# A change to a kernel

A Trainium2 kernel in raw Bass. Each change is traced through the code before it is run; then its result is given, and at the end why.

## The inputs

The reference program's inputs, by name, type and shape:

~~~text
x: float32 [1, 128, 512]
ctx_2048: float32 [1, 12544, 512]
L0_xattn_ln_w: float32 [512]
L0_xattn_ln_b: float32 [512]
L0_xattn_wq: float32 [2048, 512]
L0_xattn_wq_scale: float32 []
L0_xattn_q_in_scale: float32 [512]
L0_xattn_wqx: float32 [2048, 512]
L0_xattn_wqx_scale: float32 []
L0_xattn_qx_in_scale: float32 [512]
L0_xattn_wk: float32 [1024, 512]
L0_xattn_wk_scale: float32 []
L0_xattn_k_in_scale: float32 [512]
L0_xattn_wv: float32 [1024, 512]
L0_xattn_wv_scale: float32 []
L0_xattn_v_in_scale: float32 [512]
L0_xattn_w_kv_x: float32 [2048, 512]
L0_xattn_qln_w: float32 [128]
L0_xattn_qln_b: float32 [128]
L0_xattn_kln_w: float32 [128]
L0_xattn_kln_b: float32 [128]
L0_xattn_qxln_w: float32 [128]
L0_xattn_qxln_b: float32 [128]
L0_xattn_kxln_w: float32 [128]
L0_xattn_kxln_b: float32 [128]
L0_xattn_wproj: float32 [512, 4096]
L0_xattn_proj_w_scale: float32 []
L0_xattn_proj_in_scale: float32 []
L0_xattn_proj_smooth: float32 [4096]
L0_attn_ln_g: float32 [512]
L0_attn_ln_b: float32 [512]
L0_attn_Wq: float32 [512, 512]
L0_attn_bq: float32 [512]
L0_attn_Wk: float32 [512, 512]
L0_attn_bk: float32 [512]
L0_attn_Wv: float32 [512, 512]
L0_attn_bv: float32 [512]
L0_attn_Wo: float32 [512, 512]
L0_attn_bo: float32 [512]
L0_ffn_wg: float32 [32, 512]
L0_ffn_w1: float32 [32, 512, 192]
L0_ffn_v1: float32 [32, 512, 192]
L0_ffn_w2: float32 [32, 192, 512]
~~~

## The kernel

This version passes the check below. Parts that the changes do not touch are left out, as marked.

~~~python
from contextlib import ExitStack
import concourse.bass as bass
from concourse import mybir
ALU = mybir.AluOpType
ACT = mybir.ActivationFunctionType
AX = mybir.AxisListType.X
F32 = mybir.dt.float32
F16 = mybir.dt.float16
BF16 = mybir.dt.bfloat16
I32 = mybir.dt.int32
P = 128
T = 128
C = 512
NC = C // P
D = 128
NH = 16
G = 8
HPG = NH // G
S_CTX = 12544
TILES = 7
BLK = TILES * P
NBLK = S_CTX // BLK
HALF = BLK // 2
EPS = 1e-5
FP8_MAX = 448.0
W_UP = 256.0
V_UP = 16.0
Q_UP = 16.0
P_UP = 4096.0
UNITS = [(0, 1), (2, 3), (4, 5), (6,)]
TURNS = [(0, 4), (4, 7)]
SH = 16
SD = C // SH
E = 32
K_TOP = 8
F = 192
SLOTS = 8
BIG = 1e30
COLS = {}
_at = 0
for _name, _n in (("q_in", NC), ("qx_in", NC), ("k_in", NC), ("v_in", NC), ("smooth", 2 * NH),
                  ("ln_w", NC), ("ln_b", NC), ("qln_w", 1), ("qln_b", 1), ("kln_w", 1), ("kln_b", 1),
                  ("qxln_w", 1), ("qxln_b", 1), ("kxln_w", 1), ("kxln_b", 1),
                  ("ln_g2", NC), ("ln_b2", NC), ("bq", NC), ("bk", NC)):
    COLS[_name] = (_at, _at + _n)
    _at += _n
# ... lines 47 to 52 stand in the diff
        def sem(name):
            if name not in named:
                named[name] = ctx.enter_context(nc.semaphore(name))
            return named[name]
# ... lines 57 to 59 left out
        class Place:
            def __init__(self, at):
                self.at = at
            def put(self, name, shape, dt):
                n = size[dt]
                for k in shape[1:]:
                    n *= k
                t = nc.alloc_sbuf_tensor_at(name, shape, dt, offset=self.at)
                self.at += (n + 31) // 32 * 32
                assert self.at <= limit, (name, self.at, limit)
                return t
        small = Place((base0 + 31) // 32 * 32)
        ident = small.put("ident", [P, P], F32)
        causal = small.put("causal", [P, P], F32)
        cols = small.put("cols", [P, N_COLS], F32)
        rcp_in = small.put("rcp_in", [P, 4 * NC + 2 * NH], F32)
        rows = small.put("rows", [P, ROWS], F32)
        neghalf = small.put("neghalf", [P, NH], F32)
        stat = small.put("stat", [P, NH, 6], F32)
        mv = small.put("mv", [P, NH, 2], F32)
        vare = small.put("vare", [P, NH], F32)
        rstd = small.put("rstd", [P, NH], F32)
        mx = small.put("mx", [P, NH], F32)
        nmx = small.put("nmx", [P, NH], F32)
        den = small.put("den", [P, NH], F32)
        rden = small.put("rden", [P, NH], F32)
        pscale = small.put("pscale", [P, 1], F32)
        kstat = small.put("kstat", [P, 2, 2, 6], F32)
        kmv = small.put("kmv", [P, 2, 2, 2], F32)
# ... lines 89 to 94 stand in the diff
        alpha = small.put("alpha", [P, NH], F32)
        rsum = small.put("rsum", [P, NH], F32)
        lsum = small.put("lsum", [P, NH], F32)
# ... lines 98 to 102 left out
        b0 = slot_x.at
        pb = Place(b0)
        wq_s = pb.put("wq_s", [P, NC, NH * D], F32)
        wk_s = pb.put("wk_s", [P, NC, G * D], F32)
# ... lines 107 to 117 stand in the diff
        pb = Place(b0)
        slots_b = [expert_slot(pb, k) for k in range(3, 9)]
        assert pb.at <= b1
        m0 = b1
        pm = Place(m0)
        coreq = pm.put("coreq", [P, NH, T], F32)
        w_hl = pm.put("w_hl", [P, 2, NC, G, 2 * D], F16)
        ctx_s = pm.put("ctx_s", [P, NC, BLK], F32)
# ... lines 126 to 151 stand in the diff
        slots_a = [expert_slot(Place(m0 + NH * T * 4 + 32768), 0)]
        pd = Place(m1 + (2 * NC * BLK * 2 + 2 * BLK * 4 + 4 * BLK * 2 + 8 * BLK * 2))
        a_xn = pd.put("a_xn", [P, C], F32)
# ... lines 155 to 174 left out
        ps = ctx.enter_context(nc.psum_tensor("ps", [P, 8, 512], F32))
        KV, TT, SS, OO = 0, 2, 5, 7
        def col(name, k=0):
            return cols[:, COLS[name][0] + k:COLS[name][0] + k + 1]
        def scalar(name):
            k = 2 * C + SCALARS.index(name)
            return rows[:, k:k + 1]
# ... lines 182 to 184 left out
            return (b, g + k) if g + k < G else (b + 1, g + k - G)
        block = ctx.enter_context(nc.Block())
        @block.sync
# ... lines 188 to 205 stand in the diff
                sp.dma_start(ctx_s[:, :, :], ctx_view[:, :, bass.ds(b * BLK + BLK, BLK)]).then_inc(sem("ctx_in"), 16)
            def load_expert(slot, e):
                w13, wa, wb = slots[slot]
                s = sem(f"expert_in{slot}")
                sp.dma_start(w13[:, :, :], w1v1[e].rearrange("(c p) f -> p c f", p=P)).then_inc(s, 16)
                sp.dma_start(wa[:, :], w2[e][0:P, :]).then_inc(s, 16)
                sp.dma_start(wb[0:F - P, :], w2[e][P:F, :]).then_inc(s, 16)
            sp.wait_ge(sem("kv_mm"), NBLK * G * len(UNITS))
            for k, w in enumerate((Wq, Wk, Wv, Wo)):
                sp.dma_start(sw[k][:, :, :], w.rearrange("(c p) n -> p c n", p=P)).then_inc(sem(f"sw{k}_in"), 16)
            load_expert(0, 0)
            sp.wait_ge(sem("o_done"), NBLK * NH + 1)
            sp.dma_start(wg_s[:, :, :], wgT.rearrange("(c p) n -> p c n", p=P)).then_inc(sem("wg_in"), 16)
            sp.wait_ge(sem("proj_mm"), 1)
# ... lines 220 to 231 left out
            sp.dma_start(out, xs[:, :]).then_inc(sem("out_done"), 16)
            sp.wait_ge(sem("out_done"), 16)
        @block.tensor
        def _(pe):
            def transposes(dst_bank, src, n, signal, group=4):
                for k in range(n):
                    mm = pe.transpose(ps[:, dst_bank + k // group, (k % group) * P:(k % group + 1) * P], src(k), ident[:, :])
                    if k % group == group - 1 or k == n - 1:
                        mm.then_inc(sem(signal), 1)
            def project(bank, xT, w, n_blocks, signal):
                for n in range(n_blocks):
                    for c in range(NC):
                        mm = pe.matmul(ps[:, bank + n, :], xT[:, c, :], w[:, c, n * 512:(n + 1) * 512],
                                       start=(c == 0), stop=(c == NC - 1))
                    mm.then_inc(sem(signal), 1)
            pe.wait_ge(sem("ident"), 1)
# ... lines 248 to 288 stand in the diff
                first = isinstance(b, int) and b == 0 and g == 0 and u < 2
                if not first:
                    pe.wait_ge(sem("k_norm"), count(b, g, 4, u - 1))
                for i, t in enumerate(UNITS[u]):
                    o = ps[:, KV + u % 2, i * 2 * D:(i + 1) * 2 * D]
                    for c in range(NC):
                        for xp, wp in ((0, 0), (0, 1), (1, 0)):
# ... lines 296 to 308 stand in the diff
                if h == 0:
                    pe.wait_ge(sem("k_lo"), count(b, g, 2, 2))
                else:
                    pe.wait_ge(sem("probs"), count(b, g, 2, 1))
                for qp, kp in ((0, 0), (0, 1), (1, 0)):
                    for half in range(2):
                        mm = pe.matmul(ps[:, SS + half, 0:HALF], qx_hl[:, qp, head, :],
                                       khT[:, g % 2, kp, half * HALF:(half + 1) * HALF],
                                       start=(qp + kp == 0), stop=(qp == 1), skip_group_check=True)
                mm.then_inc(sem("scores_mm"), 1)
            def p_turn(b, g, h, keys_turned):
                pe.wait_ge(sem("probs"), count(b, g, 2, h + 1))
                for j, (t0, t1) in enumerate(TURNS):
                    bank = TT + (2 * h + j) % 3
                    if keys_turned and h != j:
                        pe.wait_ge(sem("k_full"), count(b, g + 1, 2, h + 1))
# ... lines 325 to 333 left out
                pe.wait_ge(sem("o_done"), count(b, g, 2, h + 1))
# ... lines 335 to 359 left out
                    mm.then_inc(sem("proj_mm"), 1)
            def step(b, g, last):
# ... lines 362 to 383 left out
                if ahead > 3:
                    kv_unit(*on(b, g, 3), 0)
                if ahead > 2:
                    if last and g:
# ... lines 388 to 405 stand in the diff
            for g in range(G):
                step(NBLK - 1, g, True)
            out_project(2 * NH - HPG - projected[0])
# ... lines 409 to 414 left out
            for k, (w, signal) in enumerate(((0, "a_QT_mm"), (1, "a_KT_mm"))):
# ... lines 416 to 420 left out
                mm.then_inc(sem(signal), 1)
# ... lines 422 to 455 left out
            with pe.Fori(0, E // SLOTS) as it:
# ... lines 457 to 464 left out
                def turn(k):
# ... lines 466 to 469 left out
                    pe.transpose(ps[0:F - P, 4 + k % 2, T:2 * T], hid[:, k % 2, P:F], ident[:, :]).then_inc(sem("hid_turn_mm"), 1)
# ... lines 471 to 481 left out
                    if k:
                        down(k - 1)
# ... lines 484 to 540 stand in the diff
                    if not first:
                        act.wait_ge(sem("k_lo"), count(b, g, 2, j - 1))
                    act.activation(kfull[:, t0 * P:t1 * P], src, ACT.Identity, bias=col("kxln_b"),
                                   scale=col("kxln_w")).then_inc(sem("k_full"), 1)
            def exps(b, g, h):
                head = g * HPG + h
                act.wait_ge(sem("nm_new"), count(b, g, 2, h + 1))
                act.activation(pr[:, h, :].rearrange("p (a n) -> p a n", a=2), ps[:, SS:SS + 2, 0:HALF], ACT.Exp,
                               bias=nm_new[:, head:head + 1], scale=1.0 / Q_UP,
                               accum_out=rsum[:, head:head + 1]).then_inc(sem("probs"), 1)
                act.activation(alpha[:, head:head + 1], nm_old[:, head:head + 1], ACT.Exp, bias=nm_new[:, head:head + 1],
                               scale=-1.0).then_inc(sem("alpha"), 1)
# ... lines 553 to 557 left out
            def step(b, g, last):
# ... lines 559 to 578 left out
                    exps(*on(b, g, 1), 0)
                if ahead > 3:
# ... lines 581 to 595 stand in the diff
            for g in range(G):
                step(NBLK - 1, g, True)
            for k in range(SH):
                act.wait_ge(sem("a_nmax"), k // 4 + 1)
                act.activation(a_P[:, k // 4, k % 4, :], a_P[:, k // 4, k % 4, :], ACT.Exp, bias=nmx[:, k:k + 1],
                               accum_out=den[:, k:k + 1]).then_inc(sem("a_probs"), 1)
# ... lines 602 to 606 left out
            act.activation(gate[:, :], ps[:, 1, 0:E], ACT.Exp, bias=nmx[:, 0:1], accum_out=den[:, 0:1]).then_inc(sem("e_exp"), 1)
# ... lines 608 to 614 left out
        def _(pool):
            links = [0]
            def link(ins):
                links[0] += 1
                ins.then_inc(sem("pool_link"), 1)
                pool.wait_ge(sem("pool_link"), links[0])
            link(pool.memset(ident[:, :], 0.0))
            pool.affine_select(out=ident[:, :], in_=ident[:, :], compare_op=ALU.not_equal, fill=1.0, base=0,
                               pattern=[[-1, P]], channel_multiplier=1).then_inc(sem("ident"), 1)
# ... lines 624 to 628 left out
            def rstds(tag, n):
                pool.wait_ge(sem(f"var_{tag}"), 1)
                link(pool.tensor_scalar(vare[:, 0:n], mv[:, 0:n, 1], EPS, 1.0, ALU.add, ALU.mult))
# ... lines 632 to 645 stand in the diff
                pool.tensor_tensor(kvar[:, u % 2, 0:n], kmv[:, u % 2, 0:n, 1], k_eps[:, 0:n], ALU.add)\
                    .then_inc(sem("k_vare"), 1)
                pool.wait_ge(sem("k_vare"), count(b, g, 4, u + 1))
                pool.tensor_tensor(krstd[:, u % 2, 0:n], kvar[:, u % 2, 0:n], neghalf[:, 0:n], ALU.pow).then_inc(sem("k_rstd"), 1)
            def k_low(b, g):
                for j, (t0, t1) in enumerate(TURNS):
                    sl = slice(t0 * P, t1 * P)
                    pool.wait_ge(sem("k_full"), count(b, g, 2, j + 1))
                    pool.tensor_tensor(khT[:, g % 2, 1, sl], kfull[:, sl], khT[:, g % 2, 0, sl], ALU.subtract)\
                        .then_inc(sem("k_lo"), 1)
            def step(b, g, last):
# ... lines 657 to 662 left out
                if ahead > 2:
                    for u in range(1, len(UNITS)):
                        k_rstd(*on(b, g, 2), u)
                        split(u)
                if ahead > 3:
# ... lines 668 to 679 stand in the diff
                for g in range(G):
                    step(b, g, False)
# ... lines 682 to 686 left out
        def _(dve):
            links = [0]
            def link(ins):
                links[0] += 1
                ins.then_inc(sem("dve_link"), 1)
                dve.wait_ge(sem("dve_link"), links[0])
            def norm_row(tag, dst, src, signal=None):
                link(dve.bn_stats(stat[:, 0, :], src))
                dve.bn_aggr(mv[:, 0, :], stat[:, 0, :]).then_inc(sem(f"var_{tag}"), 1)
                dve.wait_ge(sem(f"var_{tag}"), 1)
                dve.wait_ge(sem(f"rstd_{tag}"), 1)
                ins = dve.tensor_scalar(dst, src, mv[:, 0, 0:1], rstd[:, 0:1], ALU.subtract, ALU.mult)
                if signal:
# ... lines 700 to 717 stand in the diff
                link(dve.tensor_scalar(y_c_, y_c_, 2.0 ** -6, 1.5 * 2.0 ** 20, ALU.max, ALU.mult))
                link(dve.tensor_tensor(y_f_, y_f_, y_c_, ALU.add))
                return dve.tensor_tensor(y_f_, y_f_, y_c_, ALU.subtract)
# ... lines 721 to 724 left out
            link(dve.reciprocal(rcp_in[:, :], cols[:, 0:4 * NC + 2 * NH]))
            dve.wait_ge(sem("xnT_mm"), 1)
# ... lines 727 to 784 stand in the diff
                dve.wait_ge(sem("v_hi"), count(b, g, 4, u + 1))
                for i in range(n):
                    ins = dve.bn_stats(kstat[:, u % 2, i, :], bank[:, i * 2 * D:i * 2 * D + D])
                ins.then_inc(sem("k_stat"), 1)
                dve.wait_ge(sem("k_stat"), count(b, g, 4, u + 1))
                dve.scalar_tensor_tensor(
# ... lines 791 to 793 left out
                    op0=ALU.mult, op1=ALU.subtract).then_inc(sem("v_lo"), 1)
                for i in range(n):
                    ins = dve.bn_aggr(kmv[:, u % 2, i, :], kstat[:, u % 2, i, :])
                ins.then_inc(sem("k_var"), 1)
            def unit_norm(b, g, u):
                dve.wait_ge(sem("k_rstd"), count(b, g, 4, u + 1))
                dve.wait_ge(sem("k_var"), count(b, g, 4, u + 1))
                for i, t in enumerate(UNITS[u]):
                    ins = dve.tensor_scalar(kn[:, g % 2, t * P:(t + 1) * P], ps[:, KV + u % 2, i * 2 * D:i * 2 * D + D],
                                            kmv[:, u % 2, i, 0:1], krstd[:, u % 2, i:i + 1], ALU.subtract, ALU.mult)
                ins.then_inc(sem("k_norm"), 1)
# ... lines 805 to 828 left out
                dve.tensor_tensor(acc[:, head, :], ps[:, OO, D:2 * D], acc[:, head, :], ALU.add).then_inc(sem("o_done"), 1)
# ... lines 830 to 850 left out
            def step(b, g, last):
# ... lines 852 to 874 left out
                if ahead > 3:
                    unit_out(*on(b, g, 3), 0)
# ... lines 877 to 889 stand in the diff
            for g in range(G):
                step(NBLK - 1, g, True)
# ... lines 892 to 895 left out
            dve.wait_ge(sem("proj_mm"), 1)
# ... lines 897 to 903 left out
            for k, (dst, mm, bias) in enumerate(((a_QT, "a_QT", "bq"), (a_KT, "a_KT", "bk"))):
                dve.wait_ge(sem(mm + "_mm"), 1)
# ... lines 906 to 983 left out
    cols = np.concatenate([columns(parts[n]) for n in COLS], axis=1)
    scalars = [a[xa + n].reshape(1) for n in ("wq_scale", "wqx_scale", "wk_scale", "wv_scale", "proj_w_scale", "proj_in_scale")]
    rows = np.concatenate([a["L0_attn_bv"], a["L0_attn_bo"], *scalars])
# ... lines 987 to 1000 left out
~~~

## The check

Each version is built for the chip and then run in the instruction-level simulator with its race detector on. The run must end, and the outputs must be finite and agree with the reference within bounds. A version can fail by a data race, a semaphore race, a deadlock, NaN or inf, wrong values, a read of memory that it has not written, or a refusal by the build. The simulator fills memory that was never written with NaN and refuses most reads of bytes that still belong to an earlier tile.

## Change 1, to the kernel above

~~~diff
--- before.py
+++ after.py
@@ -47,6 +47,10 @@
 N_COLS = _at
 SCALARS = ("wq", "wqx", "wk", "wv", "proj_w", "proj_in")
 ROWS = 2 * C + len(SCALARS)
+LN_AT = {"qx": 0, "k": NH, "q": NH + G}
+N_LN = 2 * NH + G
+PIECES = (1, 2, 3, 0)
+LO_DVE = 3
 def build(nc, x, ctxT, wqT, wqxT, wkT, wvT, wkvT, wprojT, cols_in, rows_in, Wq, Wk, Wv, Wo, wgT, w1v1, w2, out):
     with ExitStack() as ctx:
         named = {}
@@ -89,6 +93,16 @@
         kvar = small.put("kvar", [P, 2, 2], F32)
         krstd = small.put("krstd", [P, 2, 2], F32)
         bmax = small.put("bmax", [P, NH], F32)
+        head_stat = small.put("head_stat", [P, N_LN, 6], F32)
+        head_mv = small.put("head_mv", [P, N_LN, 2], F32)
+        head_var = small.put("head_var", [P, N_LN], F32)
+        head_rstd = small.put("head_rstd", [P, N_LN], F32)
+        head_mul = small.put("head_mul", [P, N_LN], F32)
+        head_neg = small.put("head_neg", [P, N_LN], F32)
+        head_add = small.put("head_add", [P, N_LN], F32)
+        wscale2 = small.put("wscale2", [P, len(SCALARS)], F32)
+        wscale_neg = small.put("wscale_neg", [P, len(SCALARS)], F32)
+        qx_affine = small.put("qx_affine", [P, 2], F32)
         k_eps = small.put("k_eps", [P, 2], F32)
         nm_new = small.put("nm_new", [P, NH], F32)
         nm_old = small.put("nm_old", [P, NH], F32)
@@ -107,11 +121,12 @@
         wv_s = pb.put("wv_s", [P, NC, G * D], F32)
         b1 = pb.at
         pb = Place(b0)
-        k_sb = pb.put("k_sb", [P, G * D], F32)
-        v_sb = pb.put("v_sb", [P, G * D], F32)
-        khatT = pb.put("khatT", [P, G * D], F32)
+        qT = pb.put("qT", [P, NH, T], F32)
         probs = pb.put("probs", [P, NH, T], F32)
         probsT = pb.put("probsT", [P, NH, T], F32)
+        cq_c = pb.put("cq_c", [P, NH, T], F32)
+        cq_bf = Place(b0).put("cq_bf", [P, NH, T], BF16)
+        cq_f = Place(b0 + NH * T * 4).put("cq_f", [P, NH, T], F32)
         pb = Place(b0 + NC * NH * D * 4)
         wkv_s = pb.put("wkv_s", [P, NC, 2 * G * D], F32)
         wproj_s = Place(b0).put("wproj_s", [P, 2 * NH, C], F32)
@@ -126,26 +141,33 @@
         qx_hl = pm.put("qx_hl", [P, 2, NH, T], F16)
         m1 = pm.at
         ctx_hl = pm.put("ctx_hl", [P, 2, NC, BLK], F16)
+        m_kn = pm.at
         kn = pm.put("kn", [P, 2, BLK], F32)
         khT = pm.put("khT", [P, 2, 2, BLK], F16)
         vhl = pm.put("vhl", [P, 4, 2, BLK], F16)
         kfull = pm.put("kfull", [P, BLK], F32)
+        m_pr = pm.at
         pr = pm.put("pr", [P, 2, BLK], F32)
         prT = pm.put("prT", [P, 2, 2, BLK], F16)
         acc = pm.put("acc", [P, NH, D], F32)
         z_f = pm.put("z_f", [P, HPG, T], F32)
         z_c = pm.put("z_c", [P, HPG, T], F32)
         z_bf = pm.put("z_bf", [P, HPG, T], BF16)
-        pa = Place(m1)
-        wqx_s = pa.put("wqx_s", [P, NC, NH * D], F32)
+        wqx_s = Place(m0 + NH * T * 4).put("wqx_s", [P, NC, NH * D], F32)
+        pa = Place(m_kn)
+        xn = pa.put("xn", [P, C], F32)
+        lnT = pa.put("lnT", [P, NC, T], F32)
         y_bf = pa.put("y_bf", [P, 4 * NC, T], BF16)
         y_f = pa.put("y_f", [P, 4 * NC, T], F32)
-        y_c = pa.put("y_c", [P, 4 * NC, T], F32)
+        qx_sb = pa.put("qx_sb", [P, NH, D], F32)
+        k_sb = pa.put("k_sb", [P, G, D], F32)
+        assert pa.at <= m_pr
+        qx_full = y_f
+        pa = Place(m_pr)
         q_sb = pa.put("q_sb", [P, NH, D], F32)
-        qT = pa.put("qT", [P, NH, T], F32)
-        xq = y_c
-        lnT = pa.put("lnT", [P, NC, T], F32)
-        xn = pa.put("xn", [P, C], F32)
+        v_sb = pa.put("v_sb", [P, G * D], F32)
+        khatT = pa.put("khatT", [P, G * D], F32)
+        xq = pa.put("xq", [P, 4 * NC, T], F32)
         pd = Place(m0 + NH * T * 4)
         sw = [pd.put(f"sw{k}", [P, NC, C], F32) for k in range(4)]
         assert pd.at <= m0 + NH * T * 4 + 32768
@@ -188,18 +210,21 @@
         def _(sp):
             sp.dma_start(xs[:, :], x).then_inc(sem("x_in"), 16)
             sp.dma_start(cols[:, :], cols_in).then_inc(sem("cols_in"), 16)
+            sp.dma_start(wqx_s[:, :, :], wqxT.rearrange("(c p) n -> p c n", p=P)).then_inc(sem("wqx_in"), 16)
             sp.dma_start(rows[:, :], rows_in.partition_broadcast(P)).then_inc(sem("rows_in"), 16)
             sp.dma_start(wk_s[:, :, :], wkT.rearrange("(c p) n -> p c n", p=P)).then_inc(sem("wk_in"), 16)
             sp.dma_start(wv_s[:, :, :], wvT.rearrange("(c p) n -> p c n", p=P)).then_inc(sem("wv_in"), 16)
-            sp.dma_start(wq_s[:, :, :], wqT.rearrange("(c p) n -> p c n", p=P)).then_inc(sem("wq_in"), 16)
-            sp.dma_start(wqx_s[:, :, :], wqxT.rearrange("(c p) n -> p c n", p=P)).then_inc(sem("wqx_in"), 16)
             ctx_view = ctxT.rearrange("(c p) t -> p c t", p=P)
             sp.dma_start(ctx_s[:, :, :], ctx_view[:, :, 0:BLK]).then_inc(sem("ctx_in"), 16)
+            sp.dma_start(wq_s[:, :, :], wqT.rearrange("(c p) n -> p c n", p=P)).then_inc(sem("wq_in"), 16)
             sp.wait_ge(sem("kproj_mm"), 2)
             sp.wait_ge(sem("vproj_mm"), 2)
-            sp.dma_start(wkv_s[:, :, :], wkvT.rearrange("(c p) n -> p c n", p=P)).then_inc(sem("wkv_in"), 16)
-            sp.wait_ge(sem("own_pv_mm"), 4)
-            sp.wait_ge(sem("wkv_lo"), NC)
+            for half in range(2):
+                n = slice(half * G * D, (half + 1) * G * D)
+                sp.dma_start(wkv_s[:, :, n], wkvT.rearrange("(c p) n -> p c n", p=P)[:, :, n]).then_inc(sem(f"wkv_in{half}"), 16)
+            sp.wait_ge(sem("coreq"), 1)
+            sp.wait_ge(sem("wkv_lo_dve"), LO_DVE)
+            sp.wait_ge(sem("wkv_lo_pool"), G - LO_DVE)
             sp.dma_start(wproj_s[:, :, :], wprojT.rearrange("(c p) n -> p c n", p=P)).then_inc(sem("wproj_in"), 16)
             with sp.Fori(0, NBLK - 1) as b:
                 sp.wait_ge(sem("ctx_split"), b * TILES + TILES)
@@ -248,41 +273,55 @@
             pe.wait_ge(sem("xn2"), 1)
             transposes(0, lambda k: xn[:, k * P:(k + 1) * P], NC, "xnT_mm")
             pe.wait_ge(sem("xq"), 1)
+            pe.wait_ge(sem("wqx_in"), 16)
+            project(4, xq[:, NC:2 * NC, :], wqx_s, 4, "qxproj_mm")
+            pe.wait_ge(sem("xq"), 2)
             pe.wait_ge(sem("wk_in"), 16)
             project(0, xq[:, 2 * NC:3 * NC, :], wk_s, 2, "kproj_mm")
+            pe.wait_ge(sem("xq"), 3)
             pe.wait_ge(sem("wv_in"), 16)
             project(2, xq[:, 3 * NC:4 * NC, :], wv_s, 2, "vproj_mm")
+            pe.wait_ge(sem("qx_hat"), 4)
+            transposes(4, lambda k: qx_sb[:, k, :], NH, "qxhatT_mm")
+            pe.wait_ge(sem("k_hat"), 2)
+            transposes(0, lambda k: k_sb[:, k, :], G, "khatT_mm")
+            pe.wait_ge(sem("xq"), 4)
             pe.wait_ge(sem("wq_in"), 16)
+            pe.wait_ge(sem("qxhatT"), 4)
             project(4, xq[:, 0:NC, :], wq_s, 4, "qproj_mm")
-            pe.wait_ge(sem("k_sb"), 2)
-            pe.wait_ge(sem("v_sb"), 2)
-            pe.wait_ge(sem("wqx_in"), 16)
-            project(0, xq[:, NC:2 * NC, :], wqx_s, 4, "qxproj_mm")
-            pe.wait_ge(sem("q_sb"), 4)
-            pe.wait_ge(sem("kn_own"), 1)
-            transposes(4, lambda k: k_sb[:, k * P:(k + 1) * P], G, "khatT_mm")
-            pe.wait_ge(sem("qn_own"), 1)
-            pe.wait_ge(sem("qx_sb"), 4)
-            transposes(0, lambda k: q_sb[:, k, :], NH, "qhatT_mm")
-            pe.wait_ge(sem("khatT"), 2)
-            pe.wait_ge(sem("qhatT"), 4)
-            for h in range(NH):
-                mm = pe.matmul(ps[:, 4 + h // 4, (h % 4) * T:(h % 4 + 1) * T], qT[:, h, :],
-                               khatT[:, (h // HPG) * P:(h // HPG + 1) * P], start=True, stop=True)
-            mm.then_inc(sem("own_scores_mm"), 1)
-            pe.wait_ge(sem("qxn"), 1)
-            transposes(0, lambda k: y_f[:, k, :], NH, "qxhatT_mm")
-            pe.wait_ge(sem("own_probs"), NH)
-            pe.wait_ge(sem("qxhatT"), 4)
-            transposes(0, lambda k: probs[:, k, :], NH, "own_probsT_mm")
-            pe.wait_ge(sem("own_probsT"), 4)
-            for h in range(NH):
-                mm = pe.matmul(ps[:, 4 + h // 4, (h % 4) * D:(h % 4 + 1) * D], probsT[:, h, :],
-                               v_sb[:, (h // HPG) * D:(h // HPG + 1) * D], start=True, stop=True)
-                if h % 4 == 3:
-                    mm.then_inc(sem("own_pv_mm"), 1)
-            pe.wait_ge(sem("core"), 1)
-            transposes(0, lambda k: q_sb[:, k, :], NH, "coreT_mm")
+            def own_q_turn():
+                for n in range(4):
+                    pe.wait_ge(sem("q_hat"), n + 1)
+                    for k in range(4 * n, 4 * n + 4):
+                        mm = pe.transpose(ps[:, 4 + n, (k % 4) * D:(k % 4 + 1) * D], q_sb[:, k, :], ident[:, :])
+                    mm.then_inc(sem("qhatT_mm"), 1)
+            def own_scores():
+                pe.wait_ge(sem("khatT"), 2)
+                for h in range(NH):
+                    if h % 4 == 0:
+                        pe.wait_ge(sem("qhatT"), h // 4 + 1)
+                    mm = pe.matmul(ps[:, 4 + h // 4, (h % 4) * T:(h % 4 + 1) * T], qT[:, h, :],
+                                   khatT[:, (h // HPG) * P:(h // HPG + 1) * P], start=True, stop=True)
+                mm.then_inc(sem("own_scores_mm"), 1)
+            def own_p_turn():
+                for n in range(4):
+                    pe.wait_ge(sem("own_probs"), 4 * n + 4)
+                    for k in range(4 * n, 4 * n + 4):
+                        mm = pe.transpose(ps[:, 4 + n, (k % 4) * T:(k % 4 + 1) * T], probs[:, k, :], ident[:, :])
+                    mm.then_inc(sem("own_probsT_mm"), 1)
+            def own_outputs():
+                for h in range(NH):
+                    if h % 4 == 0:
+                        pe.wait_ge(sem("own_probsT"), h // 4 + 1)
+                    if h == 0:
+                        pe.wait_ge(sem("v_sb"), 2)
+                    mm = pe.matmul(ps[:, 4 + h // 4, (h % 4) * D:(h % 4 + 1) * D], probsT[:, h, :],
+                                   v_sb[:, (h // HPG) * D:(h // HPG + 1) * D], start=True, stop=True)
+                    if h % 4 == 3:
+                        mm.then_inc(sem("own_pv_mm"), 1)
+            def own_o_turn():
+                pe.wait_ge(sem("core"), 1)
+                transposes(4, lambda k: q_sb[:, k, :], NH, "coreT_mm")
             def kv_unit(b, g, u, in_block=None):
                 if g == 0:
                     pe.wait_ge(sem("ctx_split"), b * TILES + (UNITS[u][-1] + 1))
@@ -296,13 +335,13 @@
                             mm = pe.matmul(o, ctx_hl[:, xp, c, t * P:(t + 1) * P], w_hl[:, wp, c, g, :],
                                            start=(c == 0 and xp + wp == 0), stop=(c == NC - 1 and xp == 1))
                 mm.then_inc(sem("kv_mm"), 1)
-            def k_turn(b, g, ring_full=True):
+            def k_turn(b, g, ring_full=True, banks=(TT + 1, TT + 2)):
                 pe.wait_ge(sem("k_norm"), count(b, g, 4, 4))
                 for j, (t0, t1) in enumerate(TURNS):
                     if j == 1 and ring_full:
                         pe.wait_ge(sem("p_lo"), count(b, g - 2, 4, 3))
                     for t in range(t0, t1):
-                        mm = pe.transpose(ps[:, TT + 1 + j, (t - t0) * P:(t - t0 + 1) * P], kn[:, g % 2, t * P:(t + 1) * P], ident[:, :])
+                        mm = pe.transpose(ps[:, banks[j], (t - t0) * P:(t - t0 + 1) * P], kn[:, g % 2, t * P:(t + 1) * P], ident[:, :])
                     mm.then_inc(sem("k_turn_mm"), 1)
             def scores(b, g, h):
                 head = g * HPG + h
@@ -388,18 +427,33 @@
                         pe.wait_ge(sem("x_taken"), g)
                     k_turn(b, g + 2)
                 outputs(b, g, 1)
-            pe.wait_ge(sem("wkv_hi"), NC)
-            pe.wait_ge(sem("wkv_lo"), NC)
-            pe.wait_ge(sem("coreT"), 2 * NH)
-            for g in range(2):
-                for u in range(len(UNITS)):
-                    kv_unit(0, g, u)
-            k_turn(0, 0, ring_full=False)
-            pe.wait_ge(sem("qx_hl"), 2)
-            scores(0, 0, 0)
+            pe.wait_ge(sem("khatT"), 2)
+            pe.wait_ge(sem("wkv_lo_dve"), 1)
+            kv_unit(0, 0, 0)
+            kv_unit(0, 0, 1)
+            own_q_turn()
+            kv_unit(0, 0, 2)
+            own_scores()
+            kv_unit(0, 0, 3)
+            pe.wait_ge(sem("wkv_lo_dve"), 2)
+            kv_unit(0, 1, 0)
+            pe.wait_ge(sem("v_sb"), 2)
+            k_turn(0, 0, ring_full=False, banks=(TT + 1, TT))
+            own_p_turn()
+            kv_unit(0, 1, 1)
+            own_outputs()
+            kv_unit(0, 1, 2)
+            own_o_turn()
+            kv_unit(0, 1, 3)
+            pe.wait_ge(sem("wkv_lo_dve"), 3)
             kv_unit(0, 2, 0)
             pe.wait_ge(sem("k_full"), 2)
-            k_turn(0, 1, ring_full=False)
+            k_turn(0, 1, ring_full=False, banks=(TT + 1, TT))
+            pe.wait_ge(sem("qx_lo"), 4)
+            pe.wait_ge(sem("coreT"), NH)
+            scores(0, 0, 0)
+            pe.wait_ge(sem("k_full"), 4)
+            pe.wait_ge(sem("wkv_lo_pool"), G - LO_DVE)
             with pe.Fori(0, NBLK - 1) as b:
                 for g in range(G):
                     step(b, g, False)
@@ -484,57 +538,65 @@
                 down(SLOTS - 1)
         @block.scalar
         def _(act):
-            act.wait_ge(sem("rows_in"), 16)
+            def ctx_high(b, t):
+                if t == 0:
+                    act.wait_ge(sem("ctx_in"), b * 16 + 16)
+                sl = slice(t * P, (t + 1) * P)
+                act.activation(ctx_hl[:, 0, :, sl], ctx_s[:, :, sl], ACT.Copy).then_inc(sem("ctx_high"), 1)
+            for n, piece in enumerate(PIECES):
+                act.wait_ge(sem("y_f"), n + 1)
+                for k in range(piece * NC, (piece + 1) * NC):
+                    ins = act.activation(xq[:, k, :], y_f[:, k, :], ACT.Copy, scale=cols[:, k:k + 1])
+                ins.then_inc(sem("xq"), 1)
+            def normalise(tag, n, dst, bank):
+                act.wait_ge(sem(f"{tag}_mul"), n + 1)
+                for h in range(4):
+                    k = LN_AT[tag] + 4 * n + h
+                    ins = act.activation(dst[:, 4 * n + h, :], ps[:, bank + n, h * D:(h + 1) * D], ACT.Identity,
+                                         bias=head_add[:, k:k + 1], scale=head_mul[:, k:k + 1])
+                ins.then_inc(sem(f"{tag}_hat"), 1)
+            for n in range(4):
+                normalise("qx", n, qx_sb, 4)
             for n in range(2):
-                act.wait_ge(sem("kproj_mm"), n + 1)
-                if n == 0:
-                    act.wait_ge(sem("qproj_mm"), 4)
-                act.activation(k_sb[:, n * 512:(n + 1) * 512], ps[:, n, :], ACT.Copy, scale=scalar("wk")).then_inc(sem("k_sb"), 1)
+                normalise("k", n, k_sb, 0)
+            for t in range(TILES):
+                ctx_high(0, t)
             for n in range(2):
                 act.wait_ge(sem("vproj_mm"), n + 1)
                 act.activation(v_sb[:, n * 512:(n + 1) * 512], ps[:, 2 + n, :], ACT.Copy, scale=scalar("wv")).then_inc(sem("v_sb"), 1)
+            act.wait_ge(sem("qx_affine"), 1)
             for n in range(4):
-                act.wait_ge(sem("qproj_mm"), n + 1)
-                act.activation(q_sb[:, 4 * n:4 * n + 4, :], ps[:, 4 + n, :].rearrange("p (a d) -> p a d", d=D), ACT.Copy,
-                               scale=scalar("wq")).then_inc(sem("q_sb"), 1)
-            for n in range(4):
-                act.wait_ge(sem("qxproj_mm"), n + 1)
-                act.activation(y_f[:, 4 * n:4 * n + 4, :], ps[:, n, :].rearrange("p (a d) -> p a d", d=D), ACT.Copy,
-                               scale=scalar("wqx")).then_inc(sem("qx_sb"), 1)
+                act.wait_ge(sem("qxhatT_mm"), n + 1)
+                src = ps[:, 4 + n, :].rearrange("p (a d) -> p a d", d=D)
+                act.activation(qx_hl[:, 0, 4 * n:4 * n + 4, :], src, ACT.Identity, bias=qx_affine[:, 1:2], scale=qx_affine[:, 0:1])
+                act.activation(qx_full[:, 4 * n:4 * n + 4, :], src, ACT.Identity, bias=qx_affine[:, 1:2], scale=qx_affine[:, 0:1])\
+                   .then_inc(sem("qxhatT"), 1)
             for n in range(2):
                 act.wait_ge(sem("khatT_mm"), n + 1)
-                act.activation(khatT[:, n * 512:(n + 1) * 512], ps[:, 4 + n, :], ACT.Identity, bias=col("kln_b"),
+                act.activation(khatT[:, n * 512:(n + 1) * 512], ps[:, n, :], ACT.Identity, bias=col("kln_b"),
                                scale=col("kln_w")).then_inc(sem("khatT"), 1)
+            def wkv_high(g):
+                if g % (G // 2) == 0:
+                    act.wait_ge(sem(f"wkv_in{g // (G // 2)}"), 16)
+                act.activation(w_hl[:, 0, :, g, :], wkv_s[:, :, g * 2 * D:(g + 1) * 2 * D], ACT.Copy, scale=W_UP)\
+                   .then_inc(sem("wkv_hi"), 1)
             for n in range(4):
-                act.wait_ge(sem("qhatT_mm"), n + 1)
-                act.activation(qT[:, 4 * n:4 * n + 4, :], ps[:, n, :].rearrange("p (a d) -> p a d", d=D), ACT.Identity,
-                               bias=col("qln_b"), scale=col("qln_w")).then_inc(sem("qhatT"), 1)
-            act.wait_ge(sem("own_nmax"), 1)
-            for h in range(NH):
-                act.activation(probs[:, h, :], ps[:, 4 + h // 4, (h % 4) * T:(h % 4 + 1) * T], ACT.Exp, bias=nmx[:, h:h + 1],
-                               scale=D ** -0.5, accum_out=den[:, h:h + 1]).then_inc(sem("own_probs"), 1)
-            for n in range(4):
-                act.wait_ge(sem("own_probsT_mm"), n + 1)
-                act.activation(probsT[:, 4 * n:4 * n + 4, :], ps[:, n, :].rearrange("p (a d) -> p a d", d=D), ACT.Copy)\
-                   .then_inc(sem("own_probsT"), 1)
-            act.wait_ge(sem("wkv_in"), 16)
-            for c in range(NC):
-                act.activation(w_hl[:, 0, c, :, :], wkv_s[:, c, :].rearrange("p (g n) -> p g n", g=G), ACT.Copy, scale=W_UP)\
-                   .then_inc(sem("wkv_hi"), 1)
+                if n < LO_DVE:
+                    wkv_high(n)
+                normalise("q", n, q_sb, 4)
+            def own_turned(dst, n, signal, **affine):
+                act.wait_ge(sem(f"{signal}_mm"), n + 1)
+                act.activation(dst[:, 4 * n:4 * n + 4, :], ps[:, 4 + n, :].rearrange("p (a d) -> p a d", d=D),
+                               ACT.Identity if affine else ACT.Copy, **affine).then_inc(sem(signal), 1)
             def v_high(b, g, u):
                 act.wait_ge(sem("kv_mm"), count(b, g, 4, u + 1))
                 n, t0 = len(UNITS[u]), UNITS[u][0]
                 act.activation(vhl[:, g % 4, 0, t0 * P:(t0 + n) * P].rearrange("p (t d) -> p t d", d=D),
                                ps[:, KV + u % 2, 0:n * 2 * D].rearrange("p (t k d) -> p t k d", k=2, d=D)[:, :, 1, :], ACT.Copy,
                                scale=V_UP / W_UP).then_inc(sem("v_hi"), 1)
-            def ctx_high(b, t):
-                if t == 0:
-                    act.wait_ge(sem("ctx_in"), b * 16 + 16)
-                sl = slice(t * P, (t + 1) * P)
-                act.activation(ctx_hl[:, 0, :, sl], ctx_s[:, :, sl], ACT.Copy).then_inc(sem("ctx_high"), 1)
-            def k_affine(b, g, first=False):
+            def k_affine(b, g, first=False, banks=(TT + 1, TT + 2)):
                 for j, (t0, t1) in enumerate(TURNS):
-                    src = ps[:, TT + 1 + j, 0:(t1 - t0) * P]
+                    src = ps[:, banks[j], 0:(t1 - t0) * P]
                     act.wait_ge(sem("k_turn_mm"), count(b, g, 2, j + 1))
                     act.activation(khT[:, g % 2, 0, t0 * P:t1 * P], src, ACT.Identity, bias=col("kxln_b"),
                                    scale=col("kxln_w")).then_inc(sem("k_hi"), 1)
@@ -581,15 +643,31 @@
                     v_high(*on(b, g, 3), 0)
                 if ahead > 2:
                     k_affine(*on(b, g, 2))
-            for t in range(TILES):
-                ctx_high(0, t)
-            for g in range(2):
-                for u in range(len(UNITS)):
-                    v_high(0, g, u)
-            k_affine(0, 0, first=True)
+            v_high(0, 0, 0)
+            v_high(0, 0, 1)
+            for n in range(4):
+                own_turned(qT, n, "qhatT", bias=col("qln_b"), scale=col("qln_w"))
+            v_high(0, 0, 2)
+            v_high(0, 0, 3)
+            wkv_high(3)
+            act.wait_ge(sem("own_nmax"), 1)
+            for h in range(NH):
+                act.activation(probs[:, h, :], ps[:, 4 + h // 4, (h % 4) * T:(h % 4 + 1) * T], ACT.Exp, bias=nmx[:, h:h + 1],
+                               scale=D ** -0.5, accum_out=den[:, h:h + 1]).then_inc(sem("own_probs"), 1)
+            v_high(0, 1, 0)
+            k_affine(0, 0, first=True, banks=(TT + 1, TT))
+            for n in range(4):
+                own_turned(probsT, n, "own_probsT")
+            v_high(0, 1, 1)
+            wkv_high(4)
+            wkv_high(5)
+            v_high(0, 1, 2)
+            wkv_high(6)
+            wkv_high(7)
+            v_high(0, 1, 3)
+            v_high(0, 2, 0)
+            k_affine(0, 1, banks=(TT + 1, TT))
             exps(0, 0, 0)
-            v_high(0, 2, 0)
-            k_affine(0, 1)
             with act.Fori(0, NBLK - 1) as b:
                 for g in range(G):
                     step(b, g, False)
@@ -632,14 +710,38 @@
                 pool.tensor_tensor(rstd[:, 0:n], vare[:, 0:n], neghalf[:, 0:n], ALU.pow).then_inc(sem(f"rstd_{tag}"), 1)
             rstds("x", 1)
             rstds("x1", 1)
-            rstds("k_own", G)
-            rstds("q_own", NH)
-            rstds("qx", NH)
+            pool.wait_ge(sem("rows_in"), 16)
+            link(pool.tensor_tensor(wscale2[:, :], rows[:, 2 * C:ROWS], rows[:, 2 * C:ROWS], ALU.mult))
+            link(pool.tensor_scalar(wscale_neg[:, :], rows[:, 2 * C:ROWS], -1.0, None, ALU.mult))
+            def normaliser(tag, n):
+                at = LN_AT[tag] + 4 * n
+                k = SCALARS.index("w" + tag)
+                sl = slice(at, at + 4)
+                pool.wait_ge(sem(f"{tag}_var"), n + 1)
+                link(pool.tensor_scalar(head_var[:, sl], head_mv[:, sl, 1], wscale2[:, k:k + 1], EPS, ALU.mult, ALU.add))
+                link(pool.tensor_tensor(head_rstd[:, sl], head_var[:, sl], neghalf[:, 0:4], ALU.pow))
+                pool.tensor_scalar(head_mul[:, sl], head_rstd[:, sl], rows[:, 2 * C + k:2 * C + k + 1], None, ALU.mult)
+                link(pool.tensor_scalar(head_neg[:, sl], head_rstd[:, sl], wscale_neg[:, k:k + 1], None, ALU.mult))
+                pool.tensor_tensor(head_add[:, sl], head_mv[:, sl, 0], head_neg[:, sl], ALU.mult).then_inc(sem(f"{tag}_mul"), 1)
             def split_tile(b, t):
                 sl = slice(t * P, (t + 1) * P)
                 pool.wait_ge(sem("ctx_high"), b * TILES + (t + 1))
                 pool.tensor_tensor(ctx_hl[:, 1, :, sl], ctx_s[:, :, sl], ctx_hl[:, 0, :, sl], ALU.subtract)\
                     .then_inc(sem("ctx_split"), 1)
+            for n in range(4):
+                normaliser("qx", n)
+            for n in range(2):
+                normaliser("k", n)
+            for t in range(TILES):
+                split_tile(0, t)
+            for n in range(4):
+                normaliser("q", n)
+            def wkv_low(g):
+                pool.wait_ge(sem("wkv_hi"), g + 1)
+                link(pool.tensor_scalar(wkv_s[:, :, g * 2 * D:(g + 1) * 2 * D], wkv_s[:, :, g * 2 * D:(g + 1) * 2 * D], W_UP, None,
+                                        ALU.mult))
+                pool.tensor_tensor(w_hl[:, 1, :, g, :], wkv_s[:, :, g * 2 * D:(g + 1) * 2 * D], w_hl[:, 0, :, g, :], ALU.subtract)\
+                    .then_inc(sem("wkv_lo_pool"), 1)
             def k_rstd(b, g, u):
                 n = len(UNITS[u])
                 pool.wait_ge(sem("k_var"), count(b, g, 4, u + 1))
@@ -668,12 +770,13 @@
                     k_rstd(*on(b, g, 3), 0)
                 if ahead > 2:
                     k_low(*on(b, g, 2))
-            for t in range(TILES):
-                split_tile(0, t)
-            for g in range(2):
-                for u in range(len(UNITS)):
-                    k_rstd(0, g, u)
+            for u in range(len(UNITS)):
+                k_rstd(0, 0, u)
             k_low(0, 0)
+            wkv_low(3)
+            for u in range(len(UNITS)):
+                k_rstd(0, 1, u)
+                wkv_low(4 + u)
             k_rstd(0, 2, 0)
             k_low(0, 1)
             with pool.Fori(0, NBLK - 1) as b:
@@ -700,18 +803,14 @@
                     ins.then_inc(sem(signal), 1)
                 else:
                     link(ins)
-            def norm_heads(tag, src, n, signal):
-                for h in range(n):
-                    ins = dve.bn_stats(stat[:, h, :], src(h))
+            def head_stats(tag, n, bank):
+                dve.wait_ge(sem(f"{tag}proj_mm"), n + 1)
+                for h in range(4):
+                    ins = dve.bn_stats(head_stat[:, LN_AT[tag] + 4 * n + h, :], ps[:, bank + n, h * D:(h + 1) * D])
                 link(ins)
-                for h in range(n):
-                    ins = dve.bn_aggr(mv[:, h, :], stat[:, h, :])
-                ins.then_inc(sem(f"var_{tag}"), 1)
-                dve.wait_ge(sem(f"var_{tag}"), 1)
-                dve.wait_ge(sem(f"rstd_{tag}"), 1)
-                for h in range(n):
-                    ins = dve.tensor_scalar(src(h), src(h), mv[:, h, 0:1], rstd[:, h:h + 1], ALU.subtract, ALU.mult)
-                ins.then_inc(sem(signal), 1)
+                for h in range(4):
+                    ins = dve.bn_aggr(head_mv[:, LN_AT[tag] + 4 * n + h, :], head_stat[:, LN_AT[tag] + 4 * n + h, :])
+                ins.then_inc(sem(f"{tag}_var"), 1)
             def round_fp8(y_bf_, y_f_, y_c_):
                 link(dve.tensor_copy(y_f_, y_bf_))
                 link(dve.tensor_scalar(y_c_.bitcast(I32), y_f_.bitcast(I32), 0x7F800000, None, ALU.bitwise_and))
@@ -727,58 +826,56 @@
             for c in range(NC):
                 ins = dve.tensor_scalar(lnT[:, c, :], ps[:, 0, c * T:(c + 1) * T], col("ln_w", c), col("ln_b", c), ALU.mult, ALU.add)
             link(ins)
-            for k in range(4 * NC):
-                ins = dve.tensor_scalar(y_c[:, k, :], lnT[:, k % NC, :], rcp_in[:, k:k + 1], FP8_MAX, ALU.mult, ALU.min)
-            link(ins)
-            link(dve.tensor_scalar(y_bf[:, :, :], y_c[:, :, :], -FP8_MAX, None, ALU.max))
-            link(round_fp8(y_bf[:, :, :], y_f[:, :, :], y_c[:, :, :]))
-            for k in range(4 * NC):
-                ins = dve.tensor_scalar(xq[:, k, :], y_f[:, k, :], cols[:, k:k + 1], None, ALU.mult)
-            ins.then_inc(sem("xq"), 1)
-            dve.wait_ge(sem("k_sb"), 2)
-            norm_heads("k_own", lambda h: k_sb[:, h * D:(h + 1) * D], G, "kn_own")
-            dve.wait_ge(sem("q_sb"), 4)
-            norm_heads("q_own", lambda h: q_sb[:, h, :], NH, "qn_own")
-            dve.wait_ge(sem("qx_sb"), 4)
-            norm_heads("qx", lambda h: y_f[:, h, :], NH, "qxn")
-            dve.wait_ge(sem("own_scores_mm"), 1)
-            link(dve.tensor_reduce(mx[:, :].rearrange("p (a b) -> p a b", a=4),
-                                   ps[:, 4:8, :].rearrange("p a (b n) -> p a b n", b=4), AX, ALU.max))
-            dve.tensor_scalar(nmx[:, :], mx[:, :], -D ** -0.5, None, ALU.mult).then_inc(sem("own_nmax"), 1)
-            for n in range(4):
-                dve.wait_ge(sem("qxhatT_mm"), n + 1)
-                ins = dve.tensor_scalar(y_c[:, 4 * n:4 * n + 4, :], ps[:, n, :].rearrange("p (a d) -> p a d", d=D), col("qxln_w"),
-                                        col("qxln_b"), ALU.mult, ALU.add)
-                ins.then_inc(sem("qxhatT"), 1)
-            dve.wait_ge(sem("qxhatT"), 4)
-            link(dve.tensor_scalar(y_c[:, :, :], y_c[:, :, :], Q_UP * D ** -0.5, None, ALU.mult))
-            dve.tensor_copy(qx_hl[:, 0, :, :], y_c[:, :, :]).then_inc(sem("qx_hl"), 1)
-            dve.wait_ge(sem("qx_hl"), 1)
-            dve.tensor_tensor(qx_hl[:, 1, :, :], y_c[:, :, :], qx_hl[:, 0, :, :], ALU.subtract).then_inc(sem("qx_hl"), 1)
-            for c in range(NC):
-                dve.wait_ge(sem("wkv_hi"), c + 1)
-                dve.scalar_tensor_tensor(out=w_hl[:, 1, c, :, :].rearrange("p g n -> p (g n)"), in0=wkv_s[:, c, :], scalar=W_UP,
-                                         in1=w_hl[:, 0, c, :, :].rearrange("p g n -> p (g n)"), op0=ALU.mult,
-                                         op1=ALU.subtract).then_inc(sem("wkv_lo"), 1)
-            dve.wait_ge(sem("own_probs"), NH)
-            link(dve.reciprocal(rden[:, :], den[:, :]))
-            for h in range(NH):
-                dve.wait_ge(sem("own_pv_mm"), h // 4 + 1)
-                ins = dve.tensor_scalar(q_sb[:, h, :], ps[:, 4 + h // 4, (h % 4) * D:(h % 4 + 1) * D], rden[:, h:h + 1], None, ALU.mult)
-            ins.then_inc(sem("core"), 1)
-            for h in range(NH):
-                dve.wait_ge(sem("coreT_mm"), h // 4 + 1)
-                dve.tensor_scalar(y_c[:, h, :], ps[:, h // 4, (h % 4) * T:(h % 4 + 1) * T], rcp_in[:, 4 * NC + h:4 * NC + h + 1],
-                                  FP8_MAX, ALU.mult, ALU.min).then_inc(sem("coreT"), 1)
-            dve.wait_ge(sem("coreT"), NH)
-            link(dve.tensor_scalar(y_bf[:, :, :], y_c[:, :, :], -FP8_MAX, None, ALU.max))
-            link(round_fp8(y_bf[:, :, :], y_f[:, :, :], y_c[:, :, :]))
-            dve.tensor_copy(coreq[:, :, :], y_f[:, :, :]).then_inc(sem("coreT"), NH)
-            dve.wait_ge(sem("coreT"), 2 * NH)
+            for piece in PIECES:
+                k0 = piece * NC
+                part = slice(k0, k0 + NC)
+                for k in range(k0, k0 + NC):
+                    ins = dve.tensor_scalar(xq[:, k, :], lnT[:, k - k0, :], rcp_in[:, k:k + 1], FP8_MAX, ALU.mult, ALU.min)
+                link(ins)
+                link(dve.tensor_scalar(y_bf[:, part, :], xq[:, part, :], -FP8_MAX, None, ALU.max))
+                round_fp8(y_bf[:, part, :], y_f[:, part, :], xq[:, part, :]).then_inc(sem("y_f"), 1)
+            dve.tensor_scalar(qx_affine[:, :], cols[:, COLS["qxln_w"][0]:COLS["qxln_b"][1]], Q_UP * D ** -0.5, None, ALU.mult)\
+                .then_inc(sem("qx_affine"), 1)
             dve.memset(nm_old[:, :], BIG)
             dve.memset(lsum[:, :], 0.0)
-            dve.memset(acc[:, :, :], 0.0).then_inc(sem("o_done"), 1)
-            dve.wait_ge(sem("o_done"), 1)
+            for n in range(4):
+                head_stats("qx", n, 4)
+            for n in range(2):
+                head_stats("k", n, 0)
+            for n in range(4):
+                sl = slice(4 * n, 4 * n + 4)
+                dve.wait_ge(sem("qxhatT"), n + 1)
+                dve.tensor_tensor(qx_hl[:, 1, sl, :], qx_full[:, sl, :], qx_hl[:, 0, sl, :], ALU.subtract).then_inc(sem("qx_lo"), 1)
+            def wkv_low(g):
+                dve.wait_ge(sem("wkv_hi"), g + 1)
+                dve.scalar_tensor_tensor(out=w_hl[:, 1, :, g, :], in0=wkv_s[:, :, g * 2 * D:(g + 1) * 2 * D], scalar=W_UP,
+                                         in1=w_hl[:, 0, :, g, :], op0=ALU.mult, op1=ALU.subtract).then_inc(sem("wkv_lo_dve"), 1)
+            for n in range(4):
+                if n < LO_DVE:
+                    wkv_low(n)
+                head_stats("q", n, 4)
+            def own_max():
+                dve.wait_ge(sem("own_scores_mm"), 1)
+                link(dve.tensor_reduce(mx[:, :].rearrange("p (a b) -> p a b", a=4),
+                                       ps[:, 4:8, :].rearrange("p a (b n) -> p a b n", b=4), AX, ALU.max))
+                dve.tensor_scalar(nmx[:, :], mx[:, :], -D ** -0.5, None, ALU.mult).then_inc(sem("own_nmax"), 1)
+            def own_divide():
+                dve.wait_ge(sem("own_probs"), NH)
+                link(dve.reciprocal(rden[:, :], den[:, :]))
+                for h in range(NH):
+                    dve.wait_ge(sem("own_pv_mm"), h // 4 + 1)
+                    ins = dve.tensor_scalar(q_sb[:, h, :], ps[:, 4 + h // 4, (h % 4) * D:(h % 4 + 1) * D], rden[:, h:h + 1], None, ALU.mult)
+                ins.then_inc(sem("core"), 1)
+            def own_take():
+                for h in range(NH):
+                    dve.wait_ge(sem("coreT_mm"), h // 4 + 1)
+                    dve.tensor_scalar(cq_c[:, h, :], ps[:, 4 + h // 4, (h % 4) * T:(h % 4 + 1) * T],
+                                      rcp_in[:, 4 * NC + h:4 * NC + h + 1], FP8_MAX, ALU.mult, ALU.min).then_inc(sem("coreT"), 1)
+            def own_round():
+                dve.wait_ge(sem("coreT"), NH)
+                link(dve.tensor_scalar(cq_bf[:, :, :], cq_c[:, :, :], -FP8_MAX, None, ALU.max))
+                link(round_fp8(cq_bf[:, :, :], cq_f[:, :, :], cq_c[:, :, :]))
+                dve.tensor_copy(coreq[:, :, :], cq_f[:, :, :]).then_inc(sem("coreq"), 1)
             def unit_out(b, g, u):
                 n, t0 = len(UNITS[u]), UNITS[u][0]
                 bank = ps[:, KV + u % 2, :]
@@ -877,13 +974,25 @@
                 carry(b, g, 1)
                 if ahead > 3:
                     unit_norm(*on(b, g, 3), 0)
-            for g in range(2):
-                for u in range(len(UNITS)):
-                    unit_out(0, g, u)
-                    unit_norm(0, g, u)
+            def unit(b, g, u):
+                unit_out(b, g, u)
+                unit_norm(b, g, u)
+            unit(0, 0, 0)
+            unit(0, 0, 1)
+            unit(0, 0, 2)
+            own_max()
+            unit(0, 0, 3)
+            unit(0, 1, 0)
+            unit(0, 1, 1)
+            own_divide()
+            unit(0, 1, 2)
+            own_take()
+            unit(0, 1, 3)
+            unit(0, 2, 0)
+            dve.memset(acc[:, :, :], 0.0).then_inc(sem("o_done"), 1)
+            dve.wait_ge(sem("o_done"), 1)
             row_max(0, 0, 0)
-            unit_out(0, 2, 0)
-            unit_norm(0, 2, 0)
+            own_round()
             with dve.Fori(0, NBLK - 1) as b:
                 for g in range(G):
                     step(b, g, False)
~~~

### Trace

1. Hunks in order.
 - Constants: LN_AT, N_LN=40, PIECES=(1,2,3,0), LO_DVE=3.
 - Small buffers: head_*, wscale2, wscale_neg, qx_affine.
 - b0 region: qT, probs, probsT, cq_c, with cq_bf and cq_f aliased there.
 - m region: wqx_s at m0+8192; xn, lnT, y_bf, y_f, qx_sb, k_sb from m_kn; q_sb, v_sb, khatT, xq from m_pr.
 - sync: DMA order, wkv in two halves, new waits before wproj.
 - PE: the own attention is cut into pieces between kv_unit calls; k_turn gets banks.
 - ACT, Pool, DVE: per-piece xq, per-group normalisers, wkv split per g, interleaved prologue.

2. Space at b0. NH*T*4 is 8192 bytes, so qT is b0..8192, probs 8192..16384, probsT 16384..24576, cq_c 24576..32768. wq_s takes NC*NH*D*4 = 32768; wk_s is 32768..49152 and wv_s 49152..65536. wkv_s starts at 32768 and is 4*2048*4 = 32768 long. wkv_s therefore overlays wk_s and wv_s only; its load waits `kproj_mm` 2 and `vproj_mm` 2, the last readers. cq_bf (b0..4096) overlays qT, and cq_f (8192..16384) overlays probs. wproj_s is 32*512*4 = 65536 bytes at b0, over everything.

3. Space at m. Relative to m0: coreq 0..8192; w_hl 2*4*8*256*2 = 32768, to 40960; ctx_s 4*896*4 = 14336, to 55296; qx_hl 8192, to 63488 = m1. wqx_s is 8192..40960, exactly w_hl. ctx_hl is 14336, so m_kn = m1+14336. kn 7168, khT 7168, vhl 14336 and kfull 3584 give m_pr = m_kn+32256. The first pa: xn 2048, lnT 2048, y_bf 4096, y_f 8192, qx_sb 8192, k_sb 4096 = 28672, which is below 32256, so the assert holds. From m_pr: pr 7168, prT 7168, acc 8192. q_sb is 0..8192, v_sb 8192..12288, khatT 12288..16384, xq 16384..24576. acc is 14336..22528; z_f and beyond run from 22528.

4. Overlays by offset from m_kn. kn slot 0 is 0..3584, slot 1 3584..7168: over xn, lnT and y_bf (4096..8192). khT is 7168..14336: per g slot 3584, so slot 0 is 7168..10752, slot 1 10752..14336. y_f is 8192..16384. vhl is 14336..28672, 3584 per slot: slot 0 14336..17920, slot 1 17920..21504, slot 2 21504..25088. qx_sb is 16384..24576, k_sb 24576..28672. kfull is 28672..32256, over nothing.

5. Does the first writer of kn slot 0 (unit_norm(0,0,0), DVE) follow xn, lnT and y_bf? PE reads xn before `xnT_mm`, which DVE waits on; lnT and y_bf are DVE's own, and `y_f` rounds finish before `head_stats`. The last y_bf read, a tensor_copy, is linked. Closed.

6. vhl slot 0 high is 14336..16128, the y_f/qx_full tail (heads 12..15 are 8192+6144=14336..16384). Written by v_high(0,0,0) after `kv_mm` 1. Reader of qx_full: DVE `qx_lo`, n=3. Is it before? DVE program order puts qx_lo before wkv_low(0), and kv_unit(0,0,0) waits `wkv_lo_dve` 1. But that wkv_low follows qx_lo on the same engine, whose queue is strict FIFO; start is FIFO, and completion of wkv_low comes after qx_lo's. A race detector might want a wait: does one exist? PE waits `qx_lo` 4 only before scores(0,0,0), later. DVE's increment of `wkv_lo_dve` comes from a later DVE instruction; DVE instructions complete in order on a strict FIFO. The same reliance appears in `head_stats`' bn_aggr then one signal for four instructions (`ins.then_inc` on the last only). So in-order completion on an engine is a pattern that the passing code's `mm.then_inc` and `ins.then_inc` also use. ACT itself writes qx_full, and DVE's qx_lo waits `qxhatT` for it. Closed.

7. qx_full aliases y_f: ACT writes qx_full after `qxhatT_mm`, which follows qx_hat. y_f's last reader is ACT's own xq copy of piece 0, fourth in the PIECES loop, same engine and earlier. The y_f writer, DVE, is waited through `y_f` 4. Closed.

8. vhl slot 0 low is 16128..17920, in qx_sb (heads 0..2). qx_sb is read by PE transposes before `qxhatT_mm`; DVE's unit_out follows `kv_mm`, later on PE. vhl slot 2 (21504..25088) touches k_sb; PE read k_sb before `khatT_mm`, earlier again. khT slot 0 (7168..10752) is over y_bf's tail and qx_full heads; ACT writes it after `k_turn_mm`, which follows `k_norm`, DVE after qx_lo. Closed.

9. w_hl over wqx_s: ACT's first wkv_high comes after normalise qx, which needs `qx_mul`, Pool after `qx_var`, DVE after `qxproj_mm` n+1; all four were waited, so the PE reads are done. DVE and Pool write after `wkv_hi`. ctx_s at 40960 is outside wqx_s. Is ctx_hl overlaid by a pa tile? It is m1..m_kn, and pa starts at m_kn. Closed.

10. q_sb aliases pr 0..7168 and prT. `exps(0,0,0)` writes pr after `nm_new`, after DVE row_max(0,0,0), after scores on PE, which wait `coreT` 16, after the PE coreT transposes of q_sb. v_sb and khatT were read by PE earlier. acc memset (14336..22528) covers khatT's tail and xq: khatT's last read is own_scores, and DVE waited `own_scores_mm` in own_max; xq's last read is qproj, waited in head_stats. z_f over xq's tail is later. No use of these by Pool is printed.

11. b0 overlays. qT (over wq_s) is written after `qhatT_mm`, after q_hat, after `qproj_mm`. probs and probsT follow. cq_c is 24576..32768, wq_s's tail, written after. cq_bf over qT and cq_f over probs: own_round waits `coreT` 16, behind own_outputs on PE. The wproj load waits `coreq` 1, `wkv_lo_dve` 3 and `wkv_lo_pool` 5. Readers of wkv_s: ACT wkv_high 0..7 (Pool/DVE low g waits `wkv_hi` g+1), DVE g 0..2, Pool g 3..7. G-LO_DVE = 5: wkv_low(3), then 4+u for u 0..3. Readers of probs, probsT and qT end before `coreq`. Closed.

12. wkv_low on Pool: in-place multiply, linked, after `wkv_hi` g+1. The two DMA halves: g//4 selects `wkv_in0` or `wkv_in1`; G//2=4, so waits come at g 0 and 4. Column n = half*1024 of 2048, but wkv_s has 2*G*D = 2048 columns and G*D=1024. Matches. Is g = 3 within half 0? Columns 768..1024, yes.

13. w_hl coverage. kv_unit(0,0,*) needs g 0, `wkv_lo_dve` 1; g 1 at 2; g 2 at 3; steps wait the Pool five. step(0,0) with ahead 3 uses g 3, after `wkv_lo_pool` 5 waited by PE. `wkv_hi` is implied through lo.

14. PSUM. qxproj banks 4..7, kproj 0,1, vproj 2,3. qxhatT transposes into 4..7 need ACT's normalise and DVE's stats done: `qx_hat` 4. khatT into 0,1 after `k_hat` 2. qproj after `qxhatT` 4. kv_unit banks 0,1 after `khatT` 2. own_q_turn writes bank 4+n after `q_hat` n+1. own_scores overwrite bank 4+h//4 after `qhatT` n+1. own_p_turn bank 4+n after `own_probs` 4n+4; DVE's own_max precedes through `own_nmax`. own_outputs after `own_probsT`. own_o_turn after `core`. scores into 5,6 after `coreT` 16. k_turn(0,0) banks 3 and 2, after `v_sb` 2. ACT's `kfull` copy frees before k_turn(0,1), which waits `k_full` 2. step's first p_turn on TT.. is after `k_full` 4.

15. Can the prologue deadlock? kv_unit(0,0,2) waits `k_norm` 1 (count(b,g,4,u-1)=1). kv_unit(0,0,3) needs k_norm 2, kv_unit(0,1,0) needs 3. DVE: unit 0, 1, 2, own_max, unit 3. unit(0,0,2) needs `v_hi` 3: ACT does v_high 0, 1, the four qT turns, v_high 2. PE own_q_turn precedes unit 2. own_max needs own_scores (PE), which needs qT, by ACT, before v_high(2). kv_unit(0,0,3) after own_scores needs k_norm 2. Fine. k_turn(0,0) needs k_norm 4, from unit(0,0,3): DVE after own_max; ACT v_high 3 precedes its `own_nmax` wait. Then ACT exp, v_high(0,1,0), k_affine; PE k_turn then own_p_turn, kv_unit(0,1,1): waits count(0,1,4,0)=4, fine. unit(0,1,1) needs v_high(0,1,1), after own_turned. kv_unit(0,1,2) waits 5; own_o_turn waits `core`, DVE after unit(0,1,1). kv_unit(0,1,3) waits 6. kv_unit(0,2,0) waits 7, k_turn(0,1) waits 8.

16. Pool in that order: k_rstd(0,0,0..3), k_low(0,0) needs `k_full` 1,2 (ACT's k_affine), wkv_low(3) after `wkv_hi` 4, then k_rstd(0,1,0). DVE unit(0,1,0) waits on Pool past k_low(0,0), which needs k_affine; ACT k_affine needs exps, which need own_nmax, already given. k_rstd(0,1,1), wkv_low(5): `wkv_hi` 6 comes after v_high(0,1,1); k_rstd(0,1,1) itself precedes wkv_low(5). wkv_low(4) needs `wkv_hi` 5, ACT after v_high(0,1,1), which waits `v_hi`'s producer `kv_mm` only. k_rstd(0,1,1) is behind it and fine. wkv_low(6) needs `wkv_hi` 7, after v_high(0,1,2), whose kv_unit waits k_norm 5: from unit(0,1,0). k_rstd(0,1,2) precedes wkv_low(6). k_rstd(0,1,3) needs unit_out(0,1,3), and ACT's v_high(0,1,3). own_take needs own_o_turn on PE, before kv_unit(0,1,3). No cycle.

17. Early part: DVE head_stats k needs `kproj_mm`, PE after `xq` 2, ACT's copies of four pieces, all before normalise. Pool needs `rows_in`. split_tile waits `ctx_high`, ACT after k. DVE qx_lo waits `qxhatT`, ACT after `v_sb`. head_stats q follows wkv_low(n); ACT wkv_high(n) precedes normalise q n. Closed.

18. Are reads of `cols`, `rcp_in` and `rows` on ACT ordered? ACT's xq uses cols with only `y_f` waited; DVE computed rcp_in from cols after a wait in omitted lines, so y_f implies it. v_sb's `scalar("wv")` reads rows with `rows_in` removed; `qx_mul` from Pool waits `rows_in` 16. neghalf is Pool's own memset, in omitted lines. v_high uses constants only. qx_affine's slice spans qxln_w to qxln_b, adjacent columns: width 2. Closed.

19. Numerics: mul = rstd*s with var*s²+eps; add = mean*(-s*rstd). Matches (x*s - mean*s)*rstd. Folding Q_UP*D**-0.5 into the affine preserves it. head_mul's write is unlinked, but the same-engine later increment on head_add and the intervening link follow it. LN_AT qx 0..15, k 16..23, q 24..39.

20. Pool cross-instruction links: head_mul has no increment; head_neg is linked, after head_mul, same partitions per core. ACT waits `{tag}_mul`, raised on head_add; each core takes instructions in order, so completion implies head_mul. Closed.

21. Forecast: a pass. Riskiest is vhl slot 0 over qx_full, closed by `pe.wait_ge(sem("wkv_lo_dve"), 1)` behind the qx_lo subtractions. The residue is the omitted bodies of step and row_max.

Verdict before the run: it passes the check (chance of passing: 77 in 100).

### Result

The version read memory that it had not written, or went out of bounds.

~~~text
RuntimeError: Attempt to read data for sbuf tensor kmv_65 (id: 22) accessed memory that's uninitialized
~~~

## Trying a fix

The message names kmv, read before any write; it gives no line. In `head_stats` the change builds the name `f"{tag}_var"`, which for tag "k" is `k_var`, the semaphore `unit_out` already raises after writing kmv. The two key groups raise it to 2 without touching kmv. Pool's `k_rstd(0,0,0)` waits for count 1, and finds it met once the q normalisers are done, so it reads `kmv[:, 0, 0:2, 1]` while the first `bn_aggr` into kmv is still to come. Every later `k_var` wait, on Pool and in `unit_norm`, is early by 2 as well. The repair has to give head statistics their own count. Renaming both ends, in `head_stats` and `normaliser`, does so; raising the unit waits by 2 would spread the mix-up. No other printed tagged name meets an old one.

~~~diff
--- before.py
+++ after.py
@@ -718,5 +718,5 @@
                 k = SCALARS.index("w" + tag)
                 sl = slice(at, at + 4)
-                pool.wait_ge(sem(f"{tag}_var"), n + 1)
+                pool.wait_ge(sem(f"head_var_{tag}"), n + 1)
                 link(pool.tensor_scalar(head_var[:, sl], head_mv[:, sl, 1], wscale2[:, k:k + 1], EPS, ALU.mult, ALU.add))
                 link(pool.tensor_tensor(head_rstd[:, sl], head_var[:, sl], neghalf[:, 0:4], ALU.pow))
@@ -811,5 +811,5 @@
                 for h in range(4):
                     ins = dve.bn_aggr(head_mv[:, LN_AT[tag] + 4 * n + h, :], head_stat[:, LN_AT[tag] + 4 * n + h, :])
-                ins.then_inc(sem(f"{tag}_var"), 1)
+                ins.then_inc(sem(f"head_var_{tag}"), 1)
             def round_fp8(y_bf_, y_f_, y_c_):
                 link(dve.tensor_copy(y_f_, y_bf_))
~~~

With separate names, `k_var` starts from 0 at `unit_out(0,0,0)`, so each `count` again means units whose kmv is written; the head groups count to 4, 2 and 4 on their own. Space and order are unchanged, but two more semaphores are used than before. The main risk is a fault in the reordered prologue or a left-out body that the early read hid; the printed waits and overlays show none. Chance of passing: 85 in 100.

The patched version passed the check.

The run confirms that with names of their own for the head statistics the check passes; the patched version was not run on a chip. The patch cures the fault and gives up nothing. Two remarks are false. "two more semaphores": it is one more, since `k_var` was in use already. "No other printed tagged name meets an old one": `f"{tag}proj_mm"` does, but as intended, and only in a wait.

## Why change 1 failed

The rule comes from the code: `def sem(name)` returns one counter per name, so a wait for a count proves that its events are done only if no other increment of that name can help to reach the count before them. Before the change the own statistics went through `f"var_{tag}"` with tags such as `k_own`, which no block semaphore shared.

A chip can be harmed: the wait passes two increments early there too, and nothing else orders Pool's read after DVE's write of `kmv`, so `krstd` can be computed from leftover bytes. That is not run.

The trace in hindsight. Step 16 went wrong. It says "k_rstd(0,1,3) needs unit_out(0,1,3)" and so takes `k_rstd` to start only after DVE's variances of the same unit; with the two extra increments its wait for 8 is already met by `unit_out(0, 1, 1)`. Steps 15 and 16 ask whether each wait can be reached, never whether it is reached too soon. Step 17 passes over `head_stats` k without forming the name it increments, and step 1 lists no new semaphores. The names and the order stand in the printed lines.

Step 21's residue, the bodies of `step` and `row_max`, was not where the fault lay: it occurs in the prologue, before Pool's `Fori`. The overlay arithmetic of steps 2 to 4 recounts correctly. Step 8 places all of 16128..17920 in `qx_sb`, but 16128..16384 is still the end of `qx_full`; DVE both reads that earlier and writes it later, behind its own wait for `k_stat` in `unit_out`, so the slip does no harm.

To carry over. When a change builds semaphore names from a tag, write out each resulting name and look for it among the existing ones. For every wait on a shared counter, add up all increments that can land before it, and check that the count cannot be reached until the events it stands for are done.
